# A change to a kernel

A Trainium2 kernel in raw Bass. Each change is traced through the code before it is run; then its result is given, and at the end why.

## The inputs

From the reference program:

~~~python
kernel_name = 'mk_adj_resnorm_d2_adj_r2_7d6f2f'
~~~

The reference program's inputs, by name, type and shape:

~~~text
x: float32 [2048, 512]
adj: float32 [2048, 2048]
L0_gnn_W_seq: float32 [512, 512]
L0_gnn_a1: float32 [32]
L0_gnn_a2: float32 [32]
L0_gnn_W_out: float32 [512, 512]
L0_gnn_b_out: float32 [512]
L1_gnn_W: float32 [8, 512, 64]
L1_gnn_a1: float32 [8, 64]
L1_gnn_a2: float32 [8, 64]
L1_gnn_W1: float32 [256, 512]
L1_gnn_b1: float32 [256]
L1_gnn_W2: float32 [128, 256]
L1_gnn_b2: float32 [128]
L1_gnn_W3: float32 [256, 128]
L1_gnn_b3: float32 [256]
L1_gnn_W4: float32 [512, 256]
L1_gnn_b4: float32 [512]
~~~

## The kernel

This version passes the check below. Parts that the changes do not touch are left out, as marked.

~~~python
from contextlib import ExitStack
import concourse.bass as bass
from concourse import mybir
ds = bass.ds
P = 128
N = 2048
D = 512
T = N // P
KT = D // P
PARTS = 3
UNITS = 16
MASK_SLOTS = 8
STEP_SLOTS = 6
AHEAD = 3
NORM_AT = (5, 7, 8, 10)
THR_AT, HIGH_AT, MIDDLE_AT, BUILD_AT = 13, 10, 13, (4, 11, 14)
X1_LAG = 7
BANKS = 8
FIRST_PARTS = (slice(0, T // 2), slice(T // 2, T - 2), slice(T - 2, T))
FIRST_SHARES = len(FIRST_PARTS)
EARLY = 3
ADJ_SLOTS = 4
MASKS0 = 2 * T
BIG = 2.0 ** 80
SIGNS = 0x80808080
MINUS_TWO = 192.0
LIFT = 64.0
EPS = 1e-5
GROUPS = (0, 4, 8, 12, 16)
GROUPS2 = (0, 4, 8, 12, 14, 16)
def slot_rounds(count, slots):
    rounds = -(-count // slots)
    slot = [i for r in range(rounds) for i in range(count // rounds + (r < count % rounds))]
    last = [max(j for j in range(i - count, i) if slot[j % count] == slot[i]) for i in range(count)]
    return slot, last
class Layer:
    def __init__(self, name, heads, body_units, vector_tiles, whole_tiles):
        self.name = name
        self.H = heads
        self.DH = D // heads
        self.C = self.DH + 1
        self.W = heads * N // UNITS
        self.NI = self.W // P
        self.per_bank = self.NI // BANKS
        self.UH = UNITS // heads
        self.PT = T // self.UH
        self.GROUP = PARTS * self.C + PARTS * self.C % 2
        self.TILE = 2 * self.GROUP
        self.SB = body_units
        self.Q = UNITS // body_units
        self.vector_tiles = vector_tiles
        self.whole_tiles = whole_tiles
        self.scalar_tiles = [t for t in range(T) if t not in vector_tiles]
        self.split_tiles = [t for t in range(T) if t not in whole_tiles]
        self.step_slot, self.step_last = slot_rounds(len(self.scalar_tiles) * body_units, STEP_SLOTS)
    def head(self, q, s):
        return self.SB // self.UH * q + s // self.UH
    def pack_slot(self, s):
        return s // self.UH % 2
    def share(self, s):
        return slice(self.half(s) * self.PT, (self.half(s) + 1) * self.PT)
    def half(self, s):
        return s % self.UH
L0 = Layer("l0", 16, 2, (4, 9, 14), tuple(range(0, T, 3)))
L1 = Layer("l1", 8, 4, (), ())
LAYERS = (L0, L1)
def gat_kernel(nc, xT, x, adjT, w_seq, a1_0, a2_0, w_out, b_out, w_heads, a1_1, a2_1,
               w1T, b1, w2T, b2, w3T, b3, w4T, b4, out, rows, x1_keep):
    dt = mybir.dt
    ALU = mybir.AluOpType
    ACT = mybir.ActivationFunctionType
    X = mybir.AxisListType.X
    f32, bf16, f8, u32, u8 = dt.float32, dt.bfloat16, dt.float8e4, dt.uint32, dt.uint8
    RMAX = bass.bass_isa.ReduceOp.max
    ctx = ExitStack()
    with ctx:
        def sb(name, shape, dtype):
            return ctx.enter_context(nc.sbuf_tensor(name, shape, dtype))
        def sem(name):
            return ctx.enter_context(nc.semaphore(name))
        near8 = sb("near8", [P, T, N], f8)
# ... lines 82 to 88 left out
        w2_sb = net_w[:, 2048:2304].rearrange("p (k n) -> p k n", k=2)
        w3_sb = net_w[:, 2304:2560]
        b4_sb = net_w[:, 2560:3072]
        b_out_sb = sb("b_out_sb", [P, D], f32)
        b1_sb = sb("b1_sb", [P, 2], f32)
        b2_sb = sb("b2_sb", [P, 1], f32)
        b3_sb = sb("b3_sb", [P, 2], f32)
        ident = sb("ident", [P, P], f32)
        wa = sb("wa", [P, 2, KT, 32], f32)
        steps = sb("steps", [P, STEP_SLOTS, N], u8)
        before_steps = steps[:, STEP_SLOTS - 2:, :].rearrange("p s n -> p (s n)").bitcast(f32)
        ab = before_steps[:, 0:T * 32]
        tmp = before_steps[:, T * 32:T * 48]
        tmp2 = before_steps[:, T * 48:T * 64]
        bmax_part = sb("bmax_part", [P, 16], f32)
        bmax = sb("bmax", [P, 16], f32)
        BB = sb("BB", [P, T * 16 * 2], f32)
        ww = sb("ww", [P, T * 16 * 2], f32)
        thr = sb("thr", [P, T * 16 * 2], f32)
        thr_unit = sb("thr_unit", [P, 2, 2, T], f32)
        prod = sb("prod", [P, 1056], f32)
        step_v = sb("step_v", [P, N], u8)
        num = sb("num", [P, 1056], f32)
        den = sb("den", [P, 528], f32)
        rec = sb("rec", [P, T], f32)
        stats = sb("stats", [P, 2, 6], f32)
        mv = sb("mv", [P, T, 2], f32)
        std = sb("std", [P, T], f32)
        rstd = sb("rstd", [P, T], f32)
        RING0, ROW0 = 0, MASK_SLOTS * 2 * L0.W
        PACK0 = ROW0 + 2 * 4 * L0.W
        RING1, ROW1 = 0, MASK_SLOTS * 2 * L1.W
        PACK1 = ROW1 + 2 * 4 * L1.W
        ARENA = PACK0 + 2 * 2 * T * L0.TILE
        ROW_AT = {"l0": ROW0, "l1": ROW1}
        PACK_AT = {"l0": PACK0, "l1": PACK1}
        arena = sb("arena", [P, ARENA // 4], f32)
        flat = arena[:, :]
        adj_in = flat[:, 0:ADJ_SLOTS * N].rearrange("p (s n) -> p s n", s=ADJ_SLOTS)
        wprod = flat[:, ROW0 // 4:ROW0 // 4 + N]
        a_bc = flat[:, ROW0 // 4 + N:ROW0 // 4 + 2 * N].rearrange("p (v n) -> p v n", v=4)
        resid = flat[:, 0:T * D].rearrange("p (t d) -> p t d", t=T)
        scT = flat[:, 13312:13312 + 512]
        TMP = T * D
        yb = flat[:, TMP:TMP + 2 * D].rearrange("p (s d) -> p s d", s=2)
        eb = flat[:, TMP + 2 * D:TMP + 4 * D].rearrange("p (s d) -> p s d", s=2)
# ... lines 135 to 139 left out
        psum = ctx.enter_context(nc.psum_tensor("psum", [P, BANKS, 512], f32))
# ... lines 141 to 143 left out
        const_in = sem("const_in")
        net_in = sem("net_in")
        adj_in_done = [sem(f"adj_in_done_{i}") for i in range(ADJ_SLOTS)]
        adj_made = sem("adj_made")
# ... lines 148 to 151 left out
        act_gate = sem("act_gate")
        dve_gate = sem("dve_gate")
        S = {}
        for lay in LAYERS:
            for what in ("wa_made", "scores_ready", "scores_copied", "ab_ready", "bmax_part_made",
                         "bmax_made", "exps_ready", "exps_made", "a_rows_out",
                         "v_ready", "v_copied", "x_made", "hi_made", "r_made", "mid_made", "lo_made",
                         "row_loaded0", "row_loaded1", "thr_made", "step_made",
                         "compare_made", "first_made", "second_made", "mask_slots_free", "acc_ready", "acc_free",
                         "norm_order", "hid_made", "pad_made"):
# ... lines 162 to 192 left out
        def bb(lay):
            return BB[:, 0:T * lay.H * 2].rearrange("p (t h m) -> p t h m", t=T, m=2)
        def wv(lay):
            return ww[:, 0:T * lay.H * 2].rearrange("p (h t m) -> p h t m", t=T, m=2)
        def thrv(lay):
            return thr[:, 0:T * lay.H * 2].rearrange("p (h m t) -> p h m t", t=T, m=2)
        def abv(lay):
            return ab[:, 0:T * 2 * lay.H].rearrange("p (t c) -> p t c", t=T)
        def prodv(lay):
            return prod[:, 0:lay.PT * 2 * lay.C].rearrange("p (t m c) -> p t m c", t=lay.PT, m=2)
        def width(tiles):
            return tiles.stop - tiles.start
        def masks(lay, slot, m):
            o = (slot * 2 + m) * lay.W
            return flat.bitcast(f8)[:, o:o + lay.W]
        def row(lay, slot):
            o = ROW_AT[lay.name] // 4 + slot * lay.W
            return flat[:, o:o + lay.W]
        def pack(lay, slot):
            o = PACK_AT[lay.name] // 2 + slot * T * lay.TILE
            return flat.bitcast(bf16)[:, o:o + T * lay.TILE].rearrange("p (t m g) -> p t m g", t=T, m=2)
        def parts(lay, slot):
            return pack(lay, slot)[:, :, :, 0:PARTS * lay.C].rearrange("p t m (r c) -> p t m r c", r=PARTS)
        def bank_out(lay, it, m0, m1):
            c = lay.GROUP
            o = (it % lay.per_bank) * 2 * c
            return psum[:, it // lay.per_bank, o + m0 * c:o + m1 * c]
        def near(lay, s, t):
            return near8[:, t, lay.half(s) * lay.W:(lay.half(s) + 1) * lay.W]
        def v_bank(lay, t):
            return ((4, 5, 6) if lay is L0 else (6, 0, 1))[t % 3]
        BLOCK = 3
        FREED = T - BLOCK
        block = ctx.enter_context(nc.Block())
        @block.sync
        def _(sp):
            def store_rows(lay):
                sp.wait_ge(S[lay.name, "scores_copied"], 1)
                for c in range(4):
                    sp.dma_start(rows[0:lay.H, c * 512:(c + 1) * 512], scT[32 * c:32 * c + lay.H, :])\
                        .then_inc(S[lay.name, "a_rows_out"], 16)
            def load_row(lay, q, s):
                units = rows[0:lay.H, :].rearrange("h (g n) -> (h g) n", g=lay.UH)
                sp.dma_start(row(lay, s), units[ds(2 * q + s, 1), :].partition_broadcast(P))\
                    .then_inc(S[lay.name, f"row_loaded{s}"], 16)
            def later_rows(lay):
                with sp.Fori(1, UNITS // 2, 1) as q:
                    for s in range(2):
                        sp.wait_ge(S[lay.name, "first_made"], 2 * T * q + (T * s - T + MASKS0))
                        load_row(lay, q, s)
# ... lines 243 to 252 left out
            for t in range(T):
                if t >= ADJ_SLOTS:
                    sp.wait_ge(adj_made, t - ADJ_SLOTS + 1)
                sp.dma_start(adj_in[:, t % ADJ_SLOTS, :], adjT[t * P:(t + 1) * P, :])\
                    .then_inc(adj_in_done[t % ADJ_SLOTS], 16)
                if t == 3:
                    store_rows(L0)
                if t == 11:
                    sp.wait_ge(S["l1", "wa_made"], 1)
                    sp.wait_ge(S["l0", "a_rows_out"], 64)
                    load_row(L0, 0, 0)
            load_row(L0, 0, 1)
            for dst, src in ((b_out_sb[:, :], b_out.partition_broadcast(P)),
                             (b1_sb[:, :], b1), (b2_sb[:, :], b2), (b3_sb[:, :], b3)):
                sp.dma_start(dst, src).then_inc(const_in, 16)
            sp.wait_ge(S["l0", "v_ready"], T)
            sp.dma_start(w_proj[:, 0, :, :], w_out.rearrange("(k p) n -> p k n", p=P)).then_inc(w_in[2], 16)
            later_rows(L0)
            sp.wait_ge(S["l0", "acc_ready"], BANKS * UNITS)
            for t in range(T):
                if t >= 2:
                    sp.wait_ge(resid_in[t % 2], 16 * (t // 2))
# ... lines 275 to 308 left out
        def _(pool):
            nc.gpsimd.memset(ident[:, :], 0.0).then_inc(ident_step, 1)
            pool.wait_ge(ident_step, 1)
            nc.gpsimd.affine_select(out=ident[:, :], in_=ident[:, :], compare_op=ALU.not_equal, fill=1.0,
                                    base=0, pattern=[[-1, P]], channel_multiplier=1)\
                .then_inc(ident_step, 1)
            for lay in LAYERS:
                pool.wait_ge(S[lay.name, "bmax_part_made"], 1)
                nc.gpsimd.partition_all_reduce(bmax[:, 0:lay.H], bmax_part[:, 0:lay.H], P, RMAX)\
                    .then_inc(S[lay.name, "bmax_made"], 1)
        @block.scalar
        def _(act):
            def exps(lay):
                n = lay.name
                act.wait_ge(S[n, "exps_ready"], 2)
                nc.scalar.activation(BB[:, 0:T * lay.H * 2], BB[:, 0:T * lay.H * 2], ACT.Exp)\
                    .then_inc(S[n, "exps_made"], 1)
                nc.scalar.activation(ww[:, 0:T * lay.H * 2], ww[:, 0:T * lay.H * 2], ACT.Exp)\
                    .then_inc(S[n, "exps_made"], 1)
            def copy_v(lay, t):
                act.wait_ge(S[lay.name, "v_ready"], t + 1)
                nc.scalar.activation(vals[:, t, :], psum[:, v_bank(lay, t), :], ACT.Copy)\
                    .then_inc(S[lay.name, "v_copied"], 1)
            def high(lay, slot, tiles, n_made):
                act.wait_ge(S[lay.name, "x_made"], n_made)
                nc.scalar.activation(parts(lay, slot)[:, tiles, :, 0, :], prodv(lay)[:, 0:width(tiles)],
                                     ACT.Copy).then_inc(S[lay.name, "hi_made"], 1)
            def middle(lay, slot, tiles, n_made):
                act.wait_ge(S[lay.name, "r_made"], n_made)
                nc.scalar.activation(parts(lay, slot)[:, tiles, :, 1, :], prodv(lay)[:, 0:width(tiles)],
                                     ACT.Copy).then_inc(S[lay.name, "mid_made"], 1)
            def compares(lay, v_left):
                n = lay.name
                mine = lay.scalar_tiles
                def compare(q, s, c):
                    t = mine[c]
                    use = c + s * len(mine)
                    last = lay.step_last[use]
                    last_tile = last // len(mine) * T + mine[last % len(mine)]
                    act.wait_ge(S[n, "first_made"],
                                T * lay.SB * q + (last_tile + 1 + MASKS0))
                    act.sem_inc(act_gate, 1)
                    nc.scalar.activation(steps[:, lay.step_slot[use], 0:lay.W],
                                         row(lay, s % 2), ACT.Identity,
                                         bias=thr_unit[:, s % 2, 0, t:t + 1], scale=BIG)\
                        .then_inc(S[n, "step_made"], 1)
                def unit_in(q, s):
                    act.wait_ge(S[n, f"row_loaded{s % 2}"], 16 * (lay.SB // 2) * q + 16 * (s // 2 + 1))
                    act.wait_ge(S[n, "thr_made"], lay.SB * q + (s + 1))
                def unit(q, s, build, done=0):
                    if not done:
                        unit_in(q, s)
                    nxt = s + lay.UH
                    args = (lay, lay.pack_slot(nxt), lay.share(s), lay.SB * q + (s + 1 + FIRST_SHARES))
                    for c, t in enumerate(mine):
                        if c >= done:
                            compare(q, s, c)
                        if build and t == HIGH_AT:
                            if lay.half(s) == 0 and not (isinstance(q, int) and q == 0 and s == 0):
                                act.wait_ge(S[n, "acc_ready"], BANKS * lay.SB * q + BANKS * s)
                            high(*args)
                        if build and t == MIDDLE_AT:
                            middle(*args)
                def first_parts(i):
                    high(lay, 0, FIRST_PARTS[i], i + 1)
                    middle(lay, 0, FIRST_PARTS[i], i + 1)
                early = len([t for t in mine if t < EARLY])
                for t in v_left:
                    c = t - (T - 1 - early)
                    if c == 0:
                        first_parts(0)
                        unit_in(0, 0)
                    if 0 <= c < early:
                        compare(0, 0, c)
                    copy_v(lay, t)
                    if t == T - 2:
                        first_parts(1)
                first_parts(2)
                for s in range(lay.SB):
                    unit(0, s, True, early if s == 0 else 0)
                with act.Fori(1, lay.Q - 1, 1) as q:
                    for s in range(lay.SB):
                        unit(q, s, True)
                for s in range(lay.SB):
                    unit(lay.Q - 1, s, s < lay.SB - lay.UH)
            for t in range(8):
                copy_v(L0, t)
            exps(L0)
# ... lines 397 to 424 left out
            def enc_exp(t):
                act.wait_ge(min_made, t + 1)
                nc.scalar.activation(yb[:, t % 2, :], yb[:, t % 2, :], ACT.Exp).then_inc(exp_made, 1)
# ... lines 428 to 432 left out
            def relu(c, i, dst, bank, bias):
                act.wait_ge(h_ready, 5 * c + i + 1)
                nc.scalar.activation(dst, psum[:, bank, :], ACT.Relu, bias=bias).then_inc(h_made, 1)
# ... lines 436 to 465 left out
        def _(dve):
            ordered = [0]
            def link(ins):
                ordered[0] += 1
                ins.then_inc(dve_order, 1)
                dve.wait_ge(dve_order, ordered[0])
# ... lines 472 to 489 left out
            def copy_scores(lay):
                n = lay.name
                dve.wait_ge(S[n, "scores_ready"], 1)
                nc.vector.tensor_copy(scT, psum[:, 7, :]).then_inc(S[n, "scores_copied"], 1)
# ... lines 494 to 518 left out
            def convert_adj(t):
                s = t % ADJ_SLOTS
                dve.wait_ge(adj_in_done[s], 16 * (t // ADJ_SLOTS + 1))
                nc.vector.tensor_scalar(near8[:, t, :].bitcast(u8), adj_in[:, s, :], 0.0, MINUS_TWO,
                                        ALU.is_gt, ALU.mult).then_inc(adj_made, 1)
            def enc_min(t):
                if t >= 2:
                    dve.wait_ge(enc_made, t - 1)
                nc.vector.tensor_scalar(yb[:, t % 2, :], feat[:, t, :], 0.0, None, ALU.min)\
                    .then_inc(min_made, 1)
# ... lines 529 to 539 left out
            def attention(lay, part):
                n = lay.name
                mine, theirs = lay.vector_tiles, lay.scalar_tiles
                SB, UH = lay.SB, lay.UH
                def thresholds(q, s):
                    nc.vector.tensor_copy(
                        thr_unit[:, s % 2, :, :],
                        thrv(lay)[:, ds(lay.head(q, s), 1), :, :].rearrange("p o m t -> p (o m) t"))\
                        .then_inc(S[n, "thr_made"], 1)
                def build(head, slot, tiles, made, step):
                    dst = parts(lay, slot)[:, tiles]
                    src = prodv(lay)[:, 0:width(tiles)]
                    if step == 0:
                        if not (isinstance(made, int) and made == 1):
                            dve.wait_ge(S[n, "lo_made"], made - 1)
                        b_h = bb(lay)[:, tiles, ds(head, 1), :].rearrange("p t o m -> p t (o m)")
                        v_h = vals[:, tiles, ds(head * lay.DH, lay.DH)]
                        nc.vector.tensor_tensor(
                            src[:, :, :, 0:lay.DH],
                            v_h.unsqueeze(2).broadcast_to([P, width(tiles), 2, lay.DH]),
                            b_h.unsqueeze(3).broadcast_to([P, width(tiles), 2, lay.DH]), ALU.mult)
                        nc.vector.tensor_copy(src[:, :, :, lay.DH], b_h)\
                            .then_inc(S[n, "x_made"], 1)
                    elif step == 1:
                        dve.wait_ge(S[n, "hi_made"], made)
                        nc.vector.tensor_tensor(src, src, dst[:, :, :, 0, :], ALU.subtract)\
                            .then_inc(S[n, "r_made"], 1)
                    else:
                        dve.wait_ge(S[n, "mid_made"], made)
                        nc.vector.tensor_tensor(dst[:, :, :, 2, :], src, dst[:, :, :, 1, :],
                                                ALU.subtract).then_inc(S[n, "lo_made"], 1)
                def compare(q, s, t):
                    last_tile = T * s + (mine[mine.index(t) - 1] - (T if t == mine[0] else 0))
                    dve.wait_ge(S[n, "first_made"], T * SB * q + (last_tile + 1 + MASKS0))
                    dve.sem_inc(dve_gate, 1)
                    nc.vector.tensor_scalar(step_v[:, 0:lay.W], row(lay, s % 2),
                                            thr_unit[:, s % 2, 1, t:t + 1],
                                            255.0, ALU.is_ge, ALU.mult)\
                        .then_inc(S[n, "compare_made"], 1)
                def mask(q, s, t):
                    slot = t % MASK_SLOTS
                    first = isinstance(q, int) and q == 0 and s == 0
                    if first and t < MASK_SLOTS:
                        pass
                    elif t < MASK_SLOTS and t + MASK_SLOTS >= FREED:
                        dve.wait_ge(S[n, "acc_ready"], BANKS * SB * q + BANKS * s)
                    else:
                        done = max(BLOCK, t - MASK_SLOTS + 1) if t >= MASK_SLOTS \
                            else t + MASK_SLOTS + 1 - FREED
                        dve.wait_ge(S[n, "mask_slots_free"],
                                    SB * FREED * q + (FREED * s + done + MASK_SLOTS))
                    if t in mine:
                        c = mine.index(t)
                        dve.wait_ge(S[n, "compare_made"], SB * len(mine) * q + (len(mine) * s + c + 1))
                        src = step_v[:, 0:lay.W]
                    else:
                        c = theirs.index(t)
                        dve.wait_ge(S[n, "step_made"], SB * len(theirs) * q + (len(theirs) * s + c + 1))
                        src = steps[:, lay.step_slot[c + s * len(theirs)], 0:lay.W]
                    nc.vector.scalar_tensor_tensor(
                        out=masks(lay, slot, 0).bitcast(u32), in0=src.bitcast(u32), scalar=SIGNS,
                        in1=near(lay, s, t).bitcast(u32), op0=ALU.bitwise_xor, op1=ALU.bitwise_and)\
                        .then_inc(S[n, "first_made"], 1)
                def second(q, s, t):
                    if t in lay.whole_tiles:
                        return
                    slot = t % MASK_SLOTS
                    dve.wait_ge(S[n, "first_made"], T * SB * q + (T * s + t + 1 + MASKS0))
                    dve.sem_inc(dve_gate, 1)
                    nc.vector.tensor_scalar(masks(lay, slot, 1).bitcast(u32), masks(lay, slot, 0).bitcast(u32),
                                            SIGNS, 1, ALU.bitwise_and, ALU.logical_shift_right)\
                        .then_inc(S[n, "second_made"], 1)
                c = lay.GROUP
# ... lines 613 to 646 left out
                def unit(q, s, last=False):
                    first = isinstance(q, int) and q == 0 and s == 0
                    before = (q, s - 1) if s else (q - 1, SB - 1)
                    dve.wait_ge(S[n, f"row_loaded{s % 2}"], 16 * (SB // 2) * q + 16 * (s // 2 + 1))
                    share = s + UH
                    for t in range(EARLY if first else 0, T):
                        if t == AHEAD and not first:
                            for b in range(BANKS):
                                drain_bank(*before, b)
                        if t + 1 in mine:
                            compare(q, s, t + 1)
                        mask(q, s, t)
                        if not first and t in NORM_AT:
                            normalise(*before, NORM_AT.index(t))
                        if t == THR_AT and not (last and s == SB - 1):
                            thresholds(*((q, s + 1) if s + 1 < SB else (q + 1, 0)))
                        if t in BUILD_AT and not (last and share >= SB):
                            build(lay.head(q, share), lay.pack_slot(share), lay.share(s),
                                  SB * q + (s + 1 + FIRST_SHARES), BUILD_AT.index(t))
                        second(q, s, t)
                def start():
                    dve.sem_inc(S[n, "first_made"], MASKS0)
                    dve.sem_inc(S[n, "acc_free"], BANKS)
                    dve.wait_ge(S[n, "exps_made"], 2)
                    dve.wait_ge(S[n, "a_rows_out"], 64)
                    for slot in range(2):
                        nc.vector.memset(pack(lay, slot)[:, :, :, PARTS * lay.C:], 0.0)\
                            .then_inc(S[n, "pad_made"], 1)
                    if lay.whole_tiles:
                        turned = bb(lay)[:, 0:T:3, :, 1]
                        link(nc.vector.tensor_scalar(turned, turned, -1.0, None, ALU.mult))
                    thresholds(0, 0)
                    dve.wait_ge(S[n, "v_copied"], T // 2)
                    for step in range(3):
                        build(0, 0, FIRST_PARTS[0], 1, step)
                if part == "start":
                    start()
                    return
                dve.wait_ge(S[n, "thr_made"], 1)
                dve.wait_ge(S[n, "row_loaded0"], 16)
                for t in range(EARLY):
                    mask(0, 0, t)
# ... lines 689 to 711 left out
            def convert(first, end):
                for t in range(first, end):
                    convert_adj(t)
# ... lines 715 to 723 left out
            attention(L0, "units")
            dve.wait_ge(const_in, 64)
            def y_of(t):
                dve.wait_ge(o_ready, t + 1)
                nc.vector.tensor_tensor(yb[:, t % 2, :], psum[:, 2 + t % 2, :], b_out_sb[:, :], ALU.add)\
                    .then_inc(y_made, 1)
                dve.wait_ge(y_made, t + 1)
                nc.vector.tensor_scalar(eb[:, t % 2, :], yb[:, t % 2, :], 0.0, None, ALU.min)\
                    .then_inc(m_made, 1)
            def stat(t):
                link(nc.vector.bn_stats(stats[:, t % 2, :], resid[:, t, :]))
                return nc.vector.bn_aggr(mv[:, t, :], stats[:, t % 2, :])
# ... lines 736 to 744 left out
            def variances(g, made, groups=GROUPS):
                tiles = slice(*groups[g:g + 2])
                nc.vector.tensor_scalar(std[:, tiles], mv[:, tiles, 1], EPS, None, ALU.add)\
                    .then_inc(made, 1)
# ... lines 749 to 807 left out
        def _(pe):
# ... lines 809 to 831 left out
            def attention(lay):
                n = lay.name
                SB = lay.SB
                pe.wait_ge(S[n, "v_copied"], T)
                pe.wait_ge(S[n, "bmax_part_made"], 1)
                pe.wait_ge(S[n, "pad_made"], 2)
                pe.sem_inc(S[n, "mask_slots_free"], MASK_SLOTS)
                def masks_wait(q, s, t):
                    if t in lay.whole_tiles:
                        pe.wait_ge(S[n, "first_made"], T * SB * q + (T * s + t + 1 + MASKS0))
                    else:
                        split = lay.split_tiles
                        pe.wait_ge(S[n, "second_made"],
                                   len(split) * SB * q + (len(split) * s + split.index(t) + 1))
                    pe.sem_inc(pe_gate, 1)
                def products(s, t, it):
                    at = slice(it * P, (it + 1) * P)
                    first = t == 0 and it % lay.per_bank == 0
                    src = pack(lay, lay.pack_slot(s))[:, t]
                    if t in lay.whole_tiles:
                        nc.tensor.matmul(bank_out(lay, it, 0, 2),
                                         masks(lay, t % MASK_SLOTS, 0)[:, at],
                                         src.rearrange("p m c -> p (m c)"),
                                         start=first, stop=(t == T - 1), skip_group_check=True)
                        return nc.tensor.matmul(bank_out(lay, it, 1, 2), near(lay, s, t)[:, at],
                                                src[:, 1, :], start=False, stop=(t == T - 1),
                                                skip_group_check=True)
                    for m in range(2):
                        last = nc.tensor.matmul(bank_out(lay, it, m, m + 1),
                                                masks(lay, t % MASK_SLOTS, m)[:, at], src[:, m, :],
                                                start=(first and m == 0), stop=(t == T - 1),
                                                skip_group_check=True)
                    return last
# ... lines 865 to 992 left out
def kernel(x, adj, L0_gnn_W_seq, L0_gnn_a1, L0_gnn_a2, L0_gnn_W_out, L0_gnn_b_out, L1_gnn_W, L1_gnn_a1,
# ... lines 994 to 998 left out
    def flat(a, *shape):
        return np.ascontiguousarray(np.asarray(a)).reshape(*shape)
    def turned(a):
        return np.ascontiguousarray(np.asarray(a).T)
    def columns(a, n):
        return np.ascontiguousarray(np.asarray(a).reshape(n, 128).T)
# ... lines 1005 to 1018 left out
    args = [nc.dram_tensor(n, a.shape, mb.dt.from_np(a.dtype), kind="ExternalInput").ap()
            for n, a in arrays.items()]
    out = nc.dram_tensor("out", (T, P, D), mb.dt.float32, kind="ExternalOutput").ap()
    rows = nc.dram_tensor("rows", (16, N), mb.dt.float32).ap()
    x1_keep = nc.dram_tensor("x1_keep", (T, P, D), mb.dt.float32).ap()
# ... lines 1024 to 1027 left out
~~~

## The check

Each version is built for the chip and then run in the instruction-level simulator with its race detector on. The run must end, and the outputs must be finite and agree with the reference within bounds. A version can fail by a data race, a semaphore race, a deadlock, NaN or inf, wrong values, a read of memory that it has not written, or a refusal by the build. The simulator fills memory that was never written with NaN and refuses most reads of bytes that still belong to an earlier tile.

## Change 1, to the kernel above

~~~diff
--- before.py
+++ after.py
@@ -9,11 +9,10 @@
 KT = D // P
 PARTS = 3
 UNITS = 16
-MASK_SLOTS = 8
-STEP_SLOTS = 6
+FREED0 = 8
 AHEAD = 3
 NORM_AT = (5, 7, 8, 10)
-THR_AT, HIGH_AT, MIDDLE_AT, BUILD_AT = 13, 10, 13, (4, 11, 14)
+THR_AT, BUILD_AT = 3, (4, 11, 14)
 X1_LAG = 7
 BANKS = 8
 FIRST_PARTS = (slice(0, T // 2), slice(T // 2, T - 2), slice(T - 2, T))
@@ -28,13 +27,8 @@
 EPS = 1e-5
 GROUPS = (0, 4, 8, 12, 16)
 GROUPS2 = (0, 4, 8, 12, 14, 16)
-def slot_rounds(count, slots):
-    rounds = -(-count // slots)
-    slot = [i for r in range(rounds) for i in range(count // rounds + (r < count % rounds))]
-    last = [max(j for j in range(i - count, i) if slot[j % count] == slot[i]) for i in range(count)]
-    return slot, last
 class Layer:
-    def __init__(self, name, heads, body_units, vector_tiles, whole_tiles):
+    def __init__(self, name, heads, body_units, vector_tiles, whole_tiles, second_slots):
         self.name = name
         self.H = heads
         self.DH = D // heads
@@ -52,7 +46,7 @@
         self.whole_tiles = whole_tiles
         self.scalar_tiles = [t for t in range(T) if t not in vector_tiles]
         self.split_tiles = [t for t in range(T) if t not in whole_tiles]
-        self.step_slot, self.step_last = slot_rounds(len(self.scalar_tiles) * body_units, STEP_SLOTS)
+        self.SECOND = second_slots
     def head(self, q, s):
         return self.SB // self.UH * q + s // self.UH
     def pack_slot(self, s):
@@ -61,8 +55,8 @@
         return slice(self.half(s) * self.PT, (self.half(s) + 1) * self.PT)
     def half(self, s):
         return s % self.UH
-L0 = Layer("l0", 16, 2, (4, 9, 14), tuple(range(0, T, 3)))
-L1 = Layer("l1", 8, 4, (), ())
+L0 = Layer("l0", 16, 2, (4, 9, 14), tuple(range(0, T, 3)), 4)
+L1 = Layer("l1", 8, 4, (), (), 8)
 LAYERS = (L0, L1)
 def gat_kernel(nc, xT, x, adjT, w_seq, a1_0, a2_0, w_out, b_out, w_heads, a1_1, a2_1,
                w1T, b1, w2T, b2, w3T, b3, w4T, b4, out, rows, x1_keep):
@@ -89,46 +83,39 @@
         w2_sb = net_w[:, 2048:2304].rearrange("p (k n) -> p k n", k=2)
         w3_sb = net_w[:, 2304:2560]
         b4_sb = net_w[:, 2560:3072]
-        b_out_sb = sb("b_out_sb", [P, D], f32)
         b1_sb = sb("b1_sb", [P, 2], f32)
         b2_sb = sb("b2_sb", [P, 1], f32)
         b3_sb = sb("b3_sb", [P, 2], f32)
         ident = sb("ident", [P, P], f32)
         wa = sb("wa", [P, 2, KT, 32], f32)
-        steps = sb("steps", [P, STEP_SLOTS, N], u8)
-        before_steps = steps[:, STEP_SLOTS - 2:, :].rearrange("p s n -> p (s n)").bitcast(f32)
-        ab = before_steps[:, 0:T * 32]
-        tmp = before_steps[:, T * 32:T * 48]
-        tmp2 = before_steps[:, T * 48:T * 64]
         bmax_part = sb("bmax_part", [P, 16], f32)
         bmax = sb("bmax", [P, 16], f32)
         BB = sb("BB", [P, T * 16 * 2], f32)
         ww = sb("ww", [P, T * 16 * 2], f32)
         thr = sb("thr", [P, T * 16 * 2], f32)
         thr_unit = sb("thr_unit", [P, 2, 2, T], f32)
-        prod = sb("prod", [P, 1056], f32)
-        step_v = sb("step_v", [P, N], u8)
+        b_out_sb = thr[:, 0:D]
         num = sb("num", [P, 1056], f32)
+        ab = num[:, 0:T * 32]
+        tmp = num[:, T * 32:T * 48]
+        tmp2 = num[:, T * 48:T * 64]
         den = sb("den", [P, 528], f32)
         rec = sb("rec", [P, T], f32)
         stats = sb("stats", [P, 2, 6], f32)
         mv = sb("mv", [P, T, 2], f32)
         std = sb("std", [P, T], f32)
         rstd = sb("rstd", [P, T], f32)
-        RING0, ROW0 = 0, MASK_SLOTS * 2 * L0.W
-        PACK0 = ROW0 + 2 * 4 * L0.W
-        RING1, ROW1 = 0, MASK_SLOTS * 2 * L1.W
-        PACK1 = ROW1 + 2 * 4 * L1.W
-        ARENA = PACK0 + 2 * 2 * T * L0.TILE
-        ROW_AT = {"l0": ROW0, "l1": ROW1}
-        PACK_AT = {"l0": PACK0, "l1": PACK1}
+        SECOND_AT = {lay.name: T * lay.W for lay in LAYERS}
+        ROW_AT = {lay.name: (T + lay.SECOND) * lay.W for lay in LAYERS}
+        PACK_AT = {lay.name: ROW_AT[lay.name] + 2 * 4 * lay.W for lay in LAYERS}
+        ROW0, PACK0 = ROW_AT["l0"], PACK_AT["l0"]
+        ARENA = max(PACK_AT[lay.name] + 2 * 4 * T * lay.TILE for lay in LAYERS)
         arena = sb("arena", [P, ARENA // 4], f32)
         flat = arena[:, :]
-        adj_in = flat[:, 0:ADJ_SLOTS * N].rearrange("p (s n) -> p s n", s=ADJ_SLOTS)
         wprod = flat[:, ROW0 // 4:ROW0 // 4 + N]
         a_bc = flat[:, ROW0 // 4 + N:ROW0 // 4 + 2 * N].rearrange("p (v n) -> p v n", v=4)
         resid = flat[:, 0:T * D].rearrange("p (t d) -> p t d", t=T)
-        scT = flat[:, 13312:13312 + 512]
+        scT = flat[:, PACK0 // 4:PACK0 // 4 + 512]
         TMP = T * D
         yb = flat[:, TMP:TMP + 2 * D].rearrange("p (s d) -> p s d", s=2)
         eb = flat[:, TMP + 2 * D:TMP + 4 * D].rearrange("p (s d) -> p s d", s=2)
@@ -155,7 +142,7 @@
         for lay in LAYERS:
             for what in ("wa_made", "scores_ready", "scores_copied", "ab_ready", "bmax_part_made",
                          "bmax_made", "exps_ready", "exps_made", "a_rows_out",
-                         "v_ready", "v_copied", "x_made", "hi_made", "r_made", "mid_made", "lo_made",
+                         "v_ready", "v_copied", "x_made", "r_made", "lo_made",
                          "row_loaded0", "row_loaded1", "thr_made", "step_made",
                          "compare_made", "first_made", "second_made", "mask_slots_free", "acc_ready", "acc_free",
                          "norm_order", "hid_made", "pad_made"):
@@ -198,21 +185,31 @@
             return thr[:, 0:T * lay.H * 2].rearrange("p (h m t) -> p h m t", t=T, m=2)
         def abv(lay):
             return ab[:, 0:T * 2 * lay.H].rearrange("p (t c) -> p t c", t=T)
-        def prodv(lay):
-            return prod[:, 0:lay.PT * 2 * lay.C].rearrange("p (t m c) -> p t m c", t=lay.PT, m=2)
+        def adj_slot(s):
+            o = (1 + s) * N if s < 3 else PACK0 // 4 + T * L0.TILE
+            return flat[:, o:o + N]
         def width(tiles):
             return tiles.stop - tiles.start
-        def masks(lay, slot, m):
-            o = (slot * 2 + m) * lay.W
+        def firsts(lay, t):
+            return flat.bitcast(f8)[:, t * lay.W:(t + 1) * lay.W]
+        def seconds(lay, s, t):
+            use = len(lay.split_tiles) * s + lay.split_tiles.index(t)
+            o = SECOND_AT[lay.name] + use % lay.SECOND * lay.W
             return flat.bitcast(f8)[:, o:o + lay.W]
         def row(lay, slot):
             o = ROW_AT[lay.name] // 4 + slot * lay.W
             return flat[:, o:o + lay.W]
         def pack(lay, slot):
-            o = PACK_AT[lay.name] // 2 + slot * T * lay.TILE
-            return flat.bitcast(bf16)[:, o:o + T * lay.TILE].rearrange("p (t m g) -> p t m g", t=T, m=2)
+            o = PACK_AT[lay.name] // 4 + slot * T * lay.TILE
+            return flat[:, o:o + T * lay.TILE].rearrange("p (t m g) -> p t m g", t=T, m=2)
         def parts(lay, slot):
             return pack(lay, slot)[:, :, :, 0:PARTS * lay.C].rearrange("p t m (r c) -> p t m r c", r=PARTS)
+        def high_parts(lay, slot):
+            o = PACK_AT[lay.name] // 4 + slot * T * lay.TILE
+            return flat[:, o:o + T * lay.TILE].bitcast(bf16)[:, 1::2].rearrange("p (t m g) -> p t m g", t=T, m=2)
+        def high_of(lay, slot):
+            return high_parts(lay, slot)[:, :, :, 0:PARTS * lay.C]\
+                .rearrange("p t m (r c) -> p t m r c", r=PARTS)
         def bank_out(lay, it, m0, m1):
             c = lay.GROUP
             o = (it % lay.per_bank) * 2 * c
@@ -223,6 +220,16 @@
             return ((4, 5, 6) if lay is L0 else (6, 0, 1))[t % 3]
         BLOCK = 3
         FREED = T - BLOCK
+        def slot_free(engine, gate, lay, q, s, t):
+            n = lay.name
+            if isinstance(q, int) and q == 0 and s == 0:
+                return
+            if t >= FREED:
+                engine.wait_ge(S[n, "acc_ready"], BANKS * lay.SB * q + BANKS * s)
+            else:
+                engine.wait_ge(S[n, "mask_slots_free"],
+                               FREED * lay.SB * q + (FREED * (s - 1) + max(BLOCK, t + 1) + FREED0))
+            engine.sem_inc(gate, 1)
         block = ctx.enter_context(nc.Block())
         @block.sync
         def _(sp):
@@ -253,7 +260,7 @@
             for t in range(T):
                 if t >= ADJ_SLOTS:
                     sp.wait_ge(adj_made, t - ADJ_SLOTS + 1)
-                sp.dma_start(adj_in[:, t % ADJ_SLOTS, :], adjT[t * P:(t + 1) * P, :])\
+                sp.dma_start(adj_slot(t % ADJ_SLOTS), adjT[t * P:(t + 1) * P, :])\
                     .then_inc(adj_in_done[t % ADJ_SLOTS], 16)
                 if t == 3:
                     store_rows(L0)
@@ -261,13 +268,15 @@
                     sp.wait_ge(S["l1", "wa_made"], 1)
                     sp.wait_ge(S["l0", "a_rows_out"], 64)
                     load_row(L0, 0, 0)
+            sp.wait_ge(S["l0", "ab_ready"], 1)
             load_row(L0, 0, 1)
-            for dst, src in ((b_out_sb[:, :], b_out.partition_broadcast(P)),
-                             (b1_sb[:, :], b1), (b2_sb[:, :], b2), (b3_sb[:, :], b3)):
+            for dst, src in ((b1_sb[:, :], b1), (b2_sb[:, :], b2), (b3_sb[:, :], b3)):
                 sp.dma_start(dst, src).then_inc(const_in, 16)
             sp.wait_ge(S["l0", "v_ready"], T)
             sp.dma_start(w_proj[:, 0, :, :], w_out.rearrange("(k p) n -> p k n", p=P)).then_inc(w_in[2], 16)
             later_rows(L0)
+            sp.wait_ge(S["l0", "thr_made"], UNITS)
+            sp.dma_start(b_out_sb, b_out.partition_broadcast(P)).then_inc(const_in, 16)
             sp.wait_ge(S["l0", "acc_ready"], BANKS * UNITS)
             for t in range(T):
                 if t >= 2:
@@ -329,68 +338,39 @@
                 act.wait_ge(S[lay.name, "v_ready"], t + 1)
                 nc.scalar.activation(vals[:, t, :], psum[:, v_bank(lay, t), :], ACT.Copy)\
                     .then_inc(S[lay.name, "v_copied"], 1)
-            def high(lay, slot, tiles, n_made):
-                act.wait_ge(S[lay.name, "x_made"], n_made)
-                nc.scalar.activation(parts(lay, slot)[:, tiles, :, 0, :], prodv(lay)[:, 0:width(tiles)],
-                                     ACT.Copy).then_inc(S[lay.name, "hi_made"], 1)
-            def middle(lay, slot, tiles, n_made):
-                act.wait_ge(S[lay.name, "r_made"], n_made)
-                nc.scalar.activation(parts(lay, slot)[:, tiles, :, 1, :], prodv(lay)[:, 0:width(tiles)],
-                                     ACT.Copy).then_inc(S[lay.name, "mid_made"], 1)
             def compares(lay, v_left):
                 n = lay.name
                 mine = lay.scalar_tiles
                 def compare(q, s, c):
                     t = mine[c]
-                    use = c + s * len(mine)
-                    last = lay.step_last[use]
-                    last_tile = last // len(mine) * T + mine[last % len(mine)]
-                    act.wait_ge(S[n, "first_made"],
-                                T * lay.SB * q + (last_tile + 1 + MASKS0))
-                    act.sem_inc(act_gate, 1)
-                    nc.scalar.activation(steps[:, lay.step_slot[use], 0:lay.W],
+                    slot_free(act, act_gate, lay, q, s, t)
+                    nc.scalar.activation(firsts(lay, t).bitcast(u8),
                                          row(lay, s % 2), ACT.Identity,
                                          bias=thr_unit[:, s % 2, 0, t:t + 1], scale=BIG)\
                         .then_inc(S[n, "step_made"], 1)
                 def unit_in(q, s):
                     act.wait_ge(S[n, f"row_loaded{s % 2}"], 16 * (lay.SB // 2) * q + 16 * (s // 2 + 1))
                     act.wait_ge(S[n, "thr_made"], lay.SB * q + (s + 1))
-                def unit(q, s, build, done=0):
+                def unit(q, s, done=0):
                     if not done:
                         unit_in(q, s)
-                    nxt = s + lay.UH
-                    args = (lay, lay.pack_slot(nxt), lay.share(s), lay.SB * q + (s + 1 + FIRST_SHARES))
-                    for c, t in enumerate(mine):
-                        if c >= done:
-                            compare(q, s, c)
-                        if build and t == HIGH_AT:
-                            if lay.half(s) == 0 and not (isinstance(q, int) and q == 0 and s == 0):
-                                act.wait_ge(S[n, "acc_ready"], BANKS * lay.SB * q + BANKS * s)
-                            high(*args)
-                        if build and t == MIDDLE_AT:
-                            middle(*args)
-                def first_parts(i):
-                    high(lay, 0, FIRST_PARTS[i], i + 1)
-                    middle(lay, 0, FIRST_PARTS[i], i + 1)
+                    elif lay is L0:
+                        act.wait_ge(adj_made, T)
+                    for c in range(done, len(mine)):
+                        compare(q, s, c)
                 early = len([t for t in mine if t < EARLY])
                 for t in v_left:
                     c = t - (T - 1 - early)
                     if c == 0:
-                        first_parts(0)
                         unit_in(0, 0)
                     if 0 <= c < early:
                         compare(0, 0, c)
                     copy_v(lay, t)
-                    if t == T - 2:
-                        first_parts(1)
-                first_parts(2)
                 for s in range(lay.SB):
-                    unit(0, s, True, early if s == 0 else 0)
-                with act.Fori(1, lay.Q - 1, 1) as q:
+                    unit(0, s, early if s == 0 else 0)
+                with act.Fori(1, lay.Q, 1) as q:
                     for s in range(lay.SB):
-                        unit(q, s, True)
-                for s in range(lay.SB):
-                    unit(lay.Q - 1, s, s < lay.SB - lay.UH)
+                        unit(q, s)
             for t in range(8):
                 copy_v(L0, t)
             exps(L0)
@@ -519,7 +499,7 @@
             def convert_adj(t):
                 s = t % ADJ_SLOTS
                 dve.wait_ge(adj_in_done[s], 16 * (t // ADJ_SLOTS + 1))
-                nc.vector.tensor_scalar(near8[:, t, :].bitcast(u8), adj_in[:, s, :], 0.0, MINUS_TWO,
+                nc.vector.tensor_scalar(near8[:, t, :].bitcast(u8), adj_slot(s), 0.0, MINUS_TWO,
                                         ALU.is_gt, ALU.mult).then_inc(adj_made, 1)
             def enc_min(t):
                 if t >= 2:
@@ -548,65 +528,53 @@
                         .then_inc(S[n, "thr_made"], 1)
                 def build(head, slot, tiles, made, step):
                     dst = parts(lay, slot)[:, tiles]
-                    src = prodv(lay)[:, 0:width(tiles)]
+                    high = high_of(lay, slot)[:, tiles]
                     if step == 0:
-                        if not (isinstance(made, int) and made == 1):
-                            dve.wait_ge(S[n, "lo_made"], made - 1)
                         b_h = bb(lay)[:, tiles, ds(head, 1), :].rearrange("p t o m -> p t (o m)")
                         v_h = vals[:, tiles, ds(head * lay.DH, lay.DH)]
                         nc.vector.tensor_tensor(
-                            src[:, :, :, 0:lay.DH],
+                            dst[:, :, :, 0, 0:lay.DH],
                             v_h.unsqueeze(2).broadcast_to([P, width(tiles), 2, lay.DH]),
                             b_h.unsqueeze(3).broadcast_to([P, width(tiles), 2, lay.DH]), ALU.mult)
-                        nc.vector.tensor_copy(src[:, :, :, lay.DH], b_h)\
+                        nc.vector.tensor_copy(dst[:, :, :, 0, lay.DH], b_h)\
                             .then_inc(S[n, "x_made"], 1)
                     elif step == 1:
-                        dve.wait_ge(S[n, "hi_made"], made)
-                        nc.vector.tensor_tensor(src, src, dst[:, :, :, 0, :], ALU.subtract)\
-                            .then_inc(S[n, "r_made"], 1)
+                        dve.wait_ge(S[n, "x_made"], made)
+                        nc.vector.tensor_tensor(dst[:, :, :, 1, :], dst[:, :, :, 0, :], high[:, :, :, 0, :],
+                                                ALU.subtract).then_inc(S[n, "r_made"], 1)
                     else:
-                        dve.wait_ge(S[n, "mid_made"], made)
-                        nc.vector.tensor_tensor(dst[:, :, :, 2, :], src, dst[:, :, :, 1, :],
+                        dve.wait_ge(S[n, "r_made"], made)
+                        nc.vector.tensor_tensor(dst[:, :, :, 2, :], dst[:, :, :, 1, :], high[:, :, :, 1, :],
                                                 ALU.subtract).then_inc(S[n, "lo_made"], 1)
                 def compare(q, s, t):
-                    last_tile = T * s + (mine[mine.index(t) - 1] - (T if t == mine[0] else 0))
-                    dve.wait_ge(S[n, "first_made"], T * SB * q + (last_tile + 1 + MASKS0))
-                    dve.sem_inc(dve_gate, 1)
-                    nc.vector.tensor_scalar(step_v[:, 0:lay.W], row(lay, s % 2),
+                    slot_free(dve, dve_gate, lay, q, s, t)
+                    nc.vector.tensor_scalar(firsts(lay, t).bitcast(u8), row(lay, s % 2),
                                             thr_unit[:, s % 2, 1, t:t + 1],
                                             255.0, ALU.is_ge, ALU.mult)\
                         .then_inc(S[n, "compare_made"], 1)
                 def mask(q, s, t):
-                    slot = t % MASK_SLOTS
-                    first = isinstance(q, int) and q == 0 and s == 0
-                    if first and t < MASK_SLOTS:
-                        pass
-                    elif t < MASK_SLOTS and t + MASK_SLOTS >= FREED:
-                        dve.wait_ge(S[n, "acc_ready"], BANKS * SB * q + BANKS * s)
-                    else:
-                        done = max(BLOCK, t - MASK_SLOTS + 1) if t >= MASK_SLOTS \
-                            else t + MASK_SLOTS + 1 - FREED
-                        dve.wait_ge(S[n, "mask_slots_free"],
-                                    SB * FREED * q + (FREED * s + done + MASK_SLOTS))
                     if t in mine:
                         c = mine.index(t)
                         dve.wait_ge(S[n, "compare_made"], SB * len(mine) * q + (len(mine) * s + c + 1))
-                        src = step_v[:, 0:lay.W]
                     else:
                         c = theirs.index(t)
                         dve.wait_ge(S[n, "step_made"], SB * len(theirs) * q + (len(theirs) * s + c + 1))
-                        src = steps[:, lay.step_slot[c + s * len(theirs)], 0:lay.W]
+                    tile = firsts(lay, t).bitcast(u32)
                     nc.vector.scalar_tensor_tensor(
-                        out=masks(lay, slot, 0).bitcast(u32), in0=src.bitcast(u32), scalar=SIGNS,
-                        in1=near(lay, s, t).bitcast(u32), op0=ALU.bitwise_xor, op1=ALU.bitwise_and)\
-                        .then_inc(S[n, "first_made"], 1)
+                        out=tile, in0=tile, scalar=SIGNS, in1=near(lay, s, t).bitcast(u32),
+                        op0=ALU.bitwise_xor, op1=ALU.bitwise_and).then_inc(S[n, "first_made"], 1)
                 def second(q, s, t):
                     if t in lay.whole_tiles:
                         return
-                    slot = t % MASK_SLOTS
+                    split = lay.split_tiles
+                    back = split.index(t) - lay.SECOND
+                    if back >= 0:
+                        slot_free(dve, dve_gate, lay, q, s + 1, split[back])
+                    else:
+                        slot_free(dve, dve_gate, lay, q, s, split[back + len(split)])
                     dve.wait_ge(S[n, "first_made"], T * SB * q + (T * s + t + 1 + MASKS0))
                     dve.sem_inc(dve_gate, 1)
-                    nc.vector.tensor_scalar(masks(lay, slot, 1).bitcast(u32), masks(lay, slot, 0).bitcast(u32),
+                    nc.vector.tensor_scalar(seconds(lay, s, t).bitcast(u32), firsts(lay, t).bitcast(u32),
                                             SIGNS, 1, ALU.bitwise_and, ALU.logical_shift_right)\
                         .then_inc(S[n, "second_made"], 1)
                 c = lay.GROUP
@@ -664,14 +632,15 @@
                             build(lay.head(q, share), lay.pack_slot(share), lay.share(s),
                                   SB * q + (s + 1 + FIRST_SHARES), BUILD_AT.index(t))
                         second(q, s, t)
+                def clear_pad(slot):
+                    nc.vector.memset(pack(lay, slot)[:, :, :, PARTS * lay.C:], 0.0)\
+                        .then_inc(S[n, "pad_made"], 1)
                 def start():
                     dve.sem_inc(S[n, "first_made"], MASKS0)
                     dve.sem_inc(S[n, "acc_free"], BANKS)
                     dve.wait_ge(S[n, "exps_made"], 2)
                     dve.wait_ge(S[n, "a_rows_out"], 64)
-                    for slot in range(2):
-                        nc.vector.memset(pack(lay, slot)[:, :, :, PARTS * lay.C:], 0.0)\
-                            .then_inc(S[n, "pad_made"], 1)
+                    clear_pad(0)
                     if lay.whole_tiles:
                         turned = bb(lay)[:, 0:T:3, :, 1]
                         link(nc.vector.tensor_scalar(turned, turned, -1.0, None, ALU.mult))
@@ -682,6 +651,7 @@
                 if part == "start":
                     start()
                     return
+                clear_pad(1)
                 dve.wait_ge(S[n, "thr_made"], 1)
                 dve.wait_ge(S[n, "row_loaded0"], 16)
                 for t in range(EARLY):
@@ -725,7 +695,7 @@
             dve.wait_ge(const_in, 64)
             def y_of(t):
                 dve.wait_ge(o_ready, t + 1)
-                nc.vector.tensor_tensor(yb[:, t % 2, :], psum[:, 2 + t % 2, :], b_out_sb[:, :], ALU.add)\
+                nc.vector.tensor_tensor(yb[:, t % 2, :], psum[:, 2 + t % 2, :], b_out_sb, ALU.add)\
                     .then_inc(y_made, 1)
                 dve.wait_ge(y_made, t + 1)
                 nc.vector.tensor_scalar(eb[:, t % 2, :], yb[:, t % 2, :], 0.0, None, ALU.min)\
@@ -835,7 +805,7 @@
                 pe.wait_ge(S[n, "v_copied"], T)
                 pe.wait_ge(S[n, "bmax_part_made"], 1)
                 pe.wait_ge(S[n, "pad_made"], 2)
-                pe.sem_inc(S[n, "mask_slots_free"], MASK_SLOTS)
+                pe.sem_inc(S[n, "mask_slots_free"], FREED0)
                 def masks_wait(q, s, t):
                     if t in lay.whole_tiles:
                         pe.wait_ge(S[n, "first_made"], T * SB * q + (T * s + t + 1 + MASKS0))
@@ -847,18 +817,17 @@
                 def products(s, t, it):
                     at = slice(it * P, (it + 1) * P)
                     first = t == 0 and it % lay.per_bank == 0
-                    src = pack(lay, lay.pack_slot(s))[:, t]
+                    src = high_parts(lay, lay.pack_slot(s))[:, t]
                     if t in lay.whole_tiles:
                         nc.tensor.matmul(bank_out(lay, it, 0, 2),
-                                         masks(lay, t % MASK_SLOTS, 0)[:, at],
+                                         firsts(lay, t)[:, at],
                                          src.rearrange("p m c -> p (m c)"),
                                          start=first, stop=(t == T - 1), skip_group_check=True)
                         return nc.tensor.matmul(bank_out(lay, it, 1, 2), near(lay, s, t)[:, at],
                                                 src[:, 1, :], start=False, stop=(t == T - 1),
                                                 skip_group_check=True)
-                    for m in range(2):
-                        last = nc.tensor.matmul(bank_out(lay, it, m, m + 1),
-                                                masks(lay, t % MASK_SLOTS, m)[:, at], src[:, m, :],
+                    for m, tile in enumerate((firsts(lay, t), seconds(lay, s, t))):
+                        last = nc.tensor.matmul(bank_out(lay, it, m, m + 1), tile[:, at], src[:, m, :],
                                                 start=(first and m == 0), stop=(t == T - 1),
                                                 skip_group_check=True)
                     return last
~~~

### Trace

1. Diff inventory, in order.
 - Constants: `FREED0 = 8` replaces `MASK_SLOTS`; `THR_AT` goes 13 to 3; step-slot tables vanish; `second_slots` is 4 (L0) and 8 (L1).
 - SBUF: `steps`, `step_v`, `prod` and separate `b_out_sb` go; `b_out_sb` aliases `thr`; `ab`, `tmp`, `tmp2` alias `num`; the arena, `scT` and the adjacency slots move.
 - Semaphores: `hi_made`, `mid_made` go.
 - Helpers: `adj_slot`, `firsts`, `seconds`, fp32 `pack`, `high_parts`, `slot_free`.
 - SP: waits on `ab_ready`; `b_out` loads after `thr_made` 16.
 - ACT: `high`/`middle` removed, compares write `firsts`, new `adj_made` wait.
 - DVE: builds in the pack, masks in place, `second` has its own ring, pad clear is split.
 - PE: operands come from the new views.

2. Space and layout. L0 has W=2048, TILE=200; L1 has W=1024, TILE=392.
 - L0 bytes: firsts 0..32768, seconds to 40960, rows to 57344, packs of 12800 each to 82944.
 - L1 bytes: firsts 0..16384, seconds to 24576, rows to 32768, packs of 25088 each to 82944.
 - ARENA grows from 61952 to 82944, +20992. Removed are 12288+2048+4224+2048=20608. Net growth is 384 bytes; a full total cannot be formed.
 - `tmp2` ends at num[1024], inside 1056.

3. Do adjacency slots collide with early work? Slots 0..2 are bytes 8192..32768; slot 3 starts at word 14336+3200=17536, byte 70144, and ends at 78336. Early ACT compares write tiles 0,1,2, bytes 0..6144. Before tile 3, `elif lay is L0: act.wait_ge(adj_made, T)` runs. The `start` build uses pack 0, 57344..70144, ending exactly where slot 3 starts. `clear_pad(1)` moved into "units". Its order after the last convert is in left-out DVE lines, though the same queue issues both; nothing printed contradicts it.

4. Does `scT` at bytes 57344..59392 survive long enough? `start` waits `a_rows_out` 64 before `clear_pad(0)`, and `exps_made` 2, which lies downstream of the transposed scores. In L1 it straddles the two packs at 57856, under the same waits. Rows in L0 start at 40960 and cover `wprod` and `a_bc`; SP waits L1 `wa_made` before the first row load, and the second follows it. Closed.

5. Does a pass over `firsts` overwrite a live tile? `slot_free` waits `FREED*SB*q + FREED*(s-1) + max(3,t+1) + 8`. PE seeds 8 by `FREED0`. The removed wait for t=8 in unit s was `FREED*s + 3 + 8`, so tile u of unit s is freed at 13s+max(3,u+1)+8. New values, L0:
 - (0,1), t=0: 0+3+8=11.
 - (0,1), t=12: 21.
 - (0,1), t=13: `acc_ready` 8.
 - (3,0), t=5: 78-13+6+8=79.
 - (7,1), t=15: 8*15=120.
 Each names the same tile one unit earlier. PE waits `second_made` for split tiles, so a freed tile also has its DVE reader finished.

6. Is a negative grouped constant possible? At s=0, t=0 it is -13+3+8=-2, giving 26q-2, at least 24 as q starts at 1. The old minimum was +4. Integer q=0, s=0 returns early. `before = (q - 1, SB - 1)` already feeds dynamic expressions with negative terms; how a wait lowers one is not printed. The value is right; a small doubt stays with the builder.

7. The seconds ring. L0 has ten split tiles: 1,2,4,5,7,8,10,11,13,14; 20 uses per body divide by 4. L1 has 64 uses, dividing by 8.
 - L0 t=7: back=0, `slot_free(q, s+1, 1)` waits tile 1 of this unit, 13s+3+8.
 - t=14: back=5, tile 8.
 - t=1: back=-4, tile 10 of the previous unit.
 - t=4: back=-2, tile 13, hence `acc_ready`.
 - First unit: negative back returns; back=0 passes s+1=1 and does wait.
 All name the previous holder of the slot.

8. Can those waits close a cycle? At t=7 DVE wants PE's first block of tiles 0..2. It has issued masks and seconds 0..6 and drained all banks at t=3, so PE has its inputs. At t=14 tile 8 is wanted, with masks up to 13 issued. ACT's tile t needs only PE's tile t of the unit before. First-unit parts 1 and 2 are built in left-out lines; the printed ones show no cycle.

9. `THR_AT`=3 rewrites `thr_unit` half (s+1)%2, last read for unit s-1. Is that reader done? DVE's `mask` has waited `step_made` for every scalar tile of unit s-1 by then, and its own compares were consumed through `compare_made`. The first unit starts at t=3, so its call still occurs; `thr_made` reaches 1+15=16. SP's wait for `UNITS` can be met, and the last read of L0's `thr` is complete before the `b_out` DMA. `const_in` still totals 64 from four DMAs, and DVE waits 64 before `y_of`.

10. Pack rewrite too early? Old `high` waited `acc_ready` before overwriting a slot; that wait left with it, and step 0 now writes at t=4. For L0 unit s it fills slot (s+1)%2, last read by unit s-1. At t==AHEAD=3 DVE calls `drain_bank(*before, b)` for eight banks. Its body is left out, but it must await that unit's accumulators to drain them. L1 fills at half 0 the slot of the preceding pair, drained by the same call. Closed as far as printed.

11. Numbers. x is fp32 in part 0, its upper half at odd bf16 indices (`[:, 1::2]`). Part 1 = x - high(x), part 2 = part 1 - high(part 1). Truncation removes 8 significant bits each time, so three parts hold 24. Waits `x_made` made and `r_made` made count 1,2,3, then SB*q+s+4; each build increments each once. DVE same-engine reads are thus semaphore-guarded, one of the cures that the Trainium skill's Vector page names.

12. Operand legality. Moving `src[:, m, :]` has element step 2; `(m c)` merges at 100*2. Starts are 2-byte aligned, as the skill's SBUF page asks. The pad column is an fp32 zero, so its read half is written. PE needs `pad_made` 2: one from `start`, one from units.

13. Rows: SP reloads a slot at first_made 2Tq+Ts-T+32, meaning all masks of the unit two back, hence all its compares, are done. L1's ACT writes over `resid` bytes 0..16384 follow `unit_in`, whose row load is issued by SP; the ordering against x1 stores is left out.

14. Weighing. No certain fault appears. The riskiest access is DVE's step-0 write into the fp32 pack at t=4, closed by the eight `drain_bank(*before, b)` calls at t=3. Residual doubt is in the -2 constant, left-out arena users and the order at L1's start. The forecast is a pass.

Verdict before the run: it passes the check (chance of passing: 77 in 100).

### Result

The version passed the check. It also gave the right result on a Trainium2 chip.

## Why change 1 passed

A near version deadlocked:

~~~text
DeadlockException: Deadlock detected!
simulate(): machine quiescent with 8 timeline(s) still parked — deadlock:
  Core 0: ACT waits for DVE, DVE waits for ACT.
  The program has branches, so an instruction said to be still to come may never run.
  Core 0: ACT is stuck at I-386 (EventSemaphore, just before kernel.py:347): l0_thr_made (Sem138) is 1 and must be >= 2. DVE I-1500 (TensorCopy, kernel.py:525) would add 1, but comes 6 instructions after I-1490, where DVE is stuck; 3 more instructions would add to it.
[cut]
~~~

From that version to this one:

~~~diff
--- before.py
+++ after.py
@@ -13,5 +13,5 @@
 AHEAD = 3
 NORM_AT = (5, 7, 8, 10)
-THR_AT, BUILD_AT = 2, (4, 11, 14)
+THR_AT, BUILD_AT = 3, (4, 11, 14)
 X1_LAG = 7
 BANKS = 8
~~~

The easiest place to break was the move of `THR_AT`. The first unit runs `for t in range(EARLY if first else 0, T)` with `EARLY = 3`, so it sees t = 3 to 15. Its only printed call of `thresholds(0, 1)` sits under `if t == THR_AT`. With `THR_AT` at 3 the call happens on the first trip. `thr_made` goes from 1 to 2, and ACT's wait `SB * q + (s + 1)` for unit (0,1) can be met.

With `THR_AT` at 2 the first unit skips the call. ACT then waits for `l0_thr_made` ≥ 2 while it is 1, as the message says. DVE goes on to unit (0,1), where the next call, `thresholds(1, 0)`, comes only at t = 2. Before that, `mask(0, 1, 0)` needs `step_made` 14, and ACT has made 13. That is likely the instruction I-1490, with the TensorCopy I-1500 behind it. Each engine waits for the other.

The deciding rule comes from the code: the index that triggers the call must lie in the shortened range. The message confirms it. The passing kernel before the change had `THR_AT` at 13, well inside that range. Too early a rewrite of `thr_unit` is excluded too, because by t = 3 DVE has already waited for every compare of unit s-1.

The trace in hindsight. Step 9 decided it: "The first unit starts at t=3, so its call still occurs". This is exactly the line the near version breaks, though step 14 ranked the pack write as riskier.

Step 8 has three false details. "drained all banks at t=3" does not hold in unit (0,0), where `not first` skips the drain and `acc_free` is seeded with `BANKS`. "masks up to 13 issued" should be 14, since `mask` precedes `second` in the same trip. "ACT's tile t needs only PE's tile t of the unit before" is also too narrow: `unit_in` waits for the row and for `thr_made` from DVE, which is the wait that fails in the near version, tiles 0 and 1 wait for the block of three, and tiles from 13 on wait for `acc_ready`. None of these changes its finding for this version.

The result settles for this run the doubt over the -2 constant in step 6. Steps 3, 8, 10 and 13 rested partly on left-out lines: the order of the conversions, the first-unit parts, the body of `drain_bank`, and the x1 stores.

To carry over. When a change moves the loop index at which one engine prepares the next unit's data, check that the index lies inside every version of the loop, including a shortened first pass, and that the other engine's wait for that unit can then be met.
